# A change to a kernel

A Trainium2 kernel in Tile for eight cores. Each change is traced through the code before it is run; then its result is given, and at the end why.

## The inputs

From the reference program:

~~~python
kernel_name = 'mk_sandwich_d1_jaxref_r4_9863d5'
~~~

The reference program's inputs, by name, type and shape, before any split over the cores:

~~~text
L0_attn_hidden_states: bfloat16 [2, 2048, 1024]
L0_attn_w_qkv: bfloat16 [1536, 1024]
L0_attn_b_qkv: bfloat16 [1536]
L0_attn_w_dense: bfloat16 [1024, 1024]
L0_attn_b_dense: bfloat16 [1024]
L0_ffn_W_base: bfloat16 [1024, 1024]
L0_ffn_b_base: bfloat16 [1024]
L0_ffn_W_router: bfloat16 [8, 1024]
L0_ffn_A: bfloat16 [8, 16, 1024]
L0_ffn_B: bfloat16 [8, 1024, 16]
~~~

## The kernel

This version passes the check below. Parts that the changes do not touch are left out, as marked.

~~~python
import functools
import numpy as np
import ml_dtypes
from concourse import mybir
import concourse.bass as bass
from concourse.masks import make_identity
ACT = mybir.ActivationFunctionType
ALU = mybir.AluOpType
F32 = mybir.dt.float32
BF = mybir.dt.bfloat16
ALL8 = ("core_a", "core_b", "hbm")
EPS = 1e-5
SM_SCALE = 1.0 / 32.0
PACE = 0.46
SAFE_LO, SAFE_HI = 1e-25, 1e25
def input_shard_spec():
    return {
        "L0_attn_hidden_states": ("core_a", None, None),
        "L0_attn_w_qkv": (None, ALL8),
        "L0_attn_w_dense": (None, ("core_a", "core_b")),
        "L0_ffn_W_base": (None, ALL8),
        "L0_ffn_W_router": (None, ALL8),
        "L0_ffn_A": (None, None, ALL8),
        "L0_ffn_B": (None, ALL8, None),
    }
def _rope_table():
    inv = (1.0 / 1000000.0 ** (np.arange(0, 32, 2, dtype=np.float32) / 32)).astype(np.float32)
    d = np.arange(128) % 32
    tab = np.zeros((4, 128, 2, 512), np.float32)
    for c in range(4):
        tok = ((4 * np.arange(8)[:, None] + c) * 64 + np.arange(64)[None, :]).reshape(-1).astype(np.float32)
        ang = (tok[None, :] * inv[d % 16][:, None]).astype(np.float32)
        tab[c, :, 0] = np.cos(ang)
        tab[c, :, 1] = np.where(d < 16, -1.0, 1.0)[:, None] * np.sin(ang)
    return tab.astype(ml_dtypes.bfloat16)
def _consts():
    t = np.zeros((128, 320), np.float32)
    for k in range(128):
        t[k, k] = 1.0
        t[k, 128 + (k ^ 16)] = 1.0
        t[k, 256 + k % 64 + 1 : 320] = -1e30
    return t.astype(ml_dtypes.bfloat16)
def _select():
    t = np.zeros((16, 8, 128), np.float32)
    for g in range(8):
        t[g, g] = 1.0
        t[8 + g, g] = 1.0
    return t.astype(ml_dtypes.bfloat16)
def kernel(tc, ins, outs):
    nc = tc.nc
    x_in = ins["L0_attn_hidden_states"]
    w_qkv, b_qkv = ins["L0_attn_w_qkv"], ins["L0_attn_b_qkv"]
    w_dense, b_dense = ins["L0_attn_w_dense"], ins["L0_attn_b_dense"]
    W_base, b_base = ins["L0_ffn_W_base"], ins["L0_ffn_b_base"]
    W_router, A_in, B_in = ins["L0_ffn_W_router"], ins["L0_ffn_A"], ins["L0_ffn_B"]
    out = outs[0]
    G = [list(range(8))]
    pid_sp = nc.sync.partition_id()
    pid_dv = nc.vector.partition_id()
    rope_dram = nc.inline_tensor(_rope_table(), name="rope_tab")
    const_dram = nc.inline_tensor(_consts(), name="const_tab")
    sel_dram = nc.inline_tensor(_select(), name="sel_tab")
    c_sp = nc.sync.snap(pid_sp % 4)
    c_dv = nc.vector.snap(pid_dv % 4)
    b4_sp = nc.sync.snap(pid_sp // 4 * 4)
    b4_dv = nc.vector.snap(pid_dv // 4 * 4)
    VG = nc.dram_tensor("vgather", [8, 9, 64, 264], BF)
    OB = [nc.dram_tensor("ogather%d" % t, [8, 128, 1024], BF) for t in range(4)]
    with (
        tc.tile_pool(name="const", bufs=1) as cst,
        tc.tile_pool(name="wts", bufs=1) as wts,
        tc.tile_pool(name="work", bufs=2) as wk,
        tc.tile_pool(name="pp", bufs=4) as ppool,
        tc.tile_pool(name="small", bufs=3) as sm,
        tc.tile_pool(name="psS", bufs=2, space=bass.MemoryType.PSUM) as psS,
        tc.tile_pool(name="psV", bufs=2, space=bass.MemoryType.PSUM) as psV,
        tc.tile_pool(name="psO", bufs=2, space=bass.MemoryType.PSUM) as psO,
    ):
        WKV = wts.tile([128, 8, 512], BF, name="WKV")
        WQ = wts.tile([128, 8, 1024], BF, name="WQ")
        WD = wts.tile([128, 8, 1024], BF, name="WD")
        WF = wts.tile([128, 8, 1288], BF, name="WF")
        KG = wts.tile([128, 72, 2, 64], BF, name="KG")
        KGv = KG[:].rearrange("p (r b) h k -> p r b (h k)", r=8)
        FL = wts.tile([128, 8, 16], BF, name="FL")
        shared = [WKV[:], WQ[:], WD[:], WF[:], KG[:], FL[:], VG[:]] + [o[:] for o in OB]
        with tc.collective(replica_groups=G, shared_outs=shared, sems=18) as cc:
            sems = list(cc.sems)
            def bcast(dst, src, pattern, acq):
                s = sems.pop(0)
                inc = cc.remote_dma_broadcast_einops(dst, src, remote_sem=s, repeat=pattern)
                cc.wait_inc(s, inc, acquire=[acq])
            ctab = cst.tile([128, 320], BF, name="ctab")
            ident, perm, cmask = ctab[:, 0:128], ctab[:, 128:256], ctab[:, 256:320]
            w_nat = wts.tile([96, 16, 128], BF, name="w_nat")
            wv = w_qkv[:, :].rearrange("(k e p) f -> p e k f", k=8, e=2)
            wnv = w_nat[:].rearrange("p (k e) f -> p e k f", e=2)
            nc.scalar.dma_start(out=wnv[:, 1], in_=wv[:, 1])
            nc.scalar.dma_start(out=ctab[:], in_=const_dram[:, :])
            nc.scalar.dma_start(out=wnv[:, 0], in_=wv[:, 0])
            brow = cst.tile([12, 128], BF, name="brow")
            bview = b_qkv[:].rearrange("(h k s d) -> h s k d", h=2, k=4, s=6, d=32)
            for h in range(2):
                nc.scalar.dma_start(
                    out=brow[h * 6 : h * 6 + 6, :].rearrange("o (k d) -> o k d", k=4), in_=bview[h]
                )
            bv = cst.tile([1, 256], BF, name="bv")
            nc.scalar.dma_start(
                out=bv[:].rearrange("o (k d) -> o k d", k=8),
                in_=b_qkv[:].rearrange("(o k s d) -> o s k d", o=1, k=8, s=6)[:, 5],
            )
            xt = wts.tile([128, 4, 1024], BF, name="xt")
            xv = x_in[0].rearrange("(t jj c i) f -> c jj i t f", c=4, i=64, jj=2)
            rope = cst.tile([128, 2, 512], BF, name="rope")
            for lo, hi in ((0, 1), (1, 4)):
                for jj in range(2):
                    nc.sync.dma_start(
                        out=xt[jj * 64 : jj * 64 + 64, lo:hi, :],
                        in_=xv[bass.ds(c_sp, 1), jj, :, lo:hi].rearrange("c i t f -> (c i) t f"),
                    )
                if lo == 0:
                    nc.sync.dma_start(
                        out=rope[:], in_=rope_dram[bass.ds(c_sp, 1)].rearrange("c p s t -> (c p) s t")
                    )
            ones1 = cst.tile([1, 128], BF, name="ones1")
            nc.gpsimd.memset(ones1[:], 1.0)
            onesb = cst.tile([128, 128], BF, name="onesb")
            nc.gpsimd.memset(onesb[:], 1.0)
            mhalf = cst.tile([128, 1], F32, name="mhalf")
            nc.gpsimd.memset(mhalf[:], -0.5)
            iota8 = cst.tile([128, 8], F32, name="iota8")
            for e in range(8):
                nc.gpsimd.memset(iota8[:, e : e + 1], float(e))
            zero = cst.tile([64, 264], BF, name="zero")
            nc.gpsimd.memset(zero[:], 0.0)
            nc.gpsimd.memset(KGv[:, :, 0, :], 0.0)
            nc.scalar.dma_start(out=VG[:, 0, :, :].rearrange("r p f -> p r f"), in_=zero[:].unsqueeze(1).broadcast_to([64, 8, 264]))
            def psum_o(dt_, n):
                t_ = psO.tile([128, 512], F32, tag="o", name="po")
                return t_[:].bitcast(dt_)[:, :n] if dt_ != F32 else t_[:, :n]
            def stage(n):
                return wk.tile([128, 1288], BF, tag="stage", name="stage", bufs=3)[:, :n]
            ptw = [None, None]
            for e in (1, 0):
                ptw[e] = psS.tile([128, 1024], F32, tag="S", name="ptw")[:].bitcast(BF)[:, 0:1024]
                for n in range(8):
                    nc.tensor.transpose(ptw[e][:, n * 96 : n * 96 + 96], w_nat[:, 2 * n + e, :], ident[0:96, 0:96])
            ev, od = (p[:, 0:768].rearrange("p (k s d) -> p s k d", k=8, s=3) for p in ptw)
            mkv = stage(512)
            nc.scalar.copy(out=mkv[:, 0:256].rearrange("p (k d) -> p k d", k=8), in_=od[:, 1])
            nc.scalar.copy(out=mkv[:, 256:512].rearrange("p (k d) -> p k d", k=8), in_=od[:, 2])
            bcast(WKV[:], mkv, "R p c -> S p R c", WKV[:])
            mq = stage(1024)
            mqv = mq.rearrange("p (h b k d) -> p b h k d", h=2, b=4, k=4)
            for s in range(4):
                src = (ev[:, s] if s < 3 else od[:, 0]).rearrange("p (h k) d -> p h k d", h=2)
                nc.scalar.copy(out=mqv[:, (s % 2) * 2 + s // 2], in_=src)
            bcast(WQ[:], mq, "R p c -> S p R c", WQ[:])
            biasT = cst.tile([128, 10], F32, name="biasT")
            pt = psum_o(BF, 1024)
            nc.tensor.transpose(pt[:, 0:12], brow[:], ident[0:12, 0:12])
            bsrc = pt[:, 0:12].rearrange("p (h s) -> p h s", h=2)
            for h in range(2):
                nc.vector.tensor_copy(
                    out=biasT[:, 4 * h : 4 * h + 4].rearrange("p (q e) -> p q e", q=2),
                    in_=bsrc[:, h, 0:4].rearrange("p (e q) -> p q e", e=2),
                )
            nc.vector.tensor_copy(out=biasT[:, 8:10], in_=bsrc[:, :, 4])
            def rstd_of(mv):
                r = sm.tile([128, 1], F32, tag="rstd", name="rstd")
                ve = sm.tile([128, 1], F32, tag="ve", name="ve")
                nc.gpsimd.tensor_scalar(out=ve[:], in0=mv[:, 1:2], scalar1=EPS, scalar2=None, op0=ALU.add)
                nc.gpsimd.tensor_tensor(out=r[:], in0=ve[:], in1=mhalf[:], op=ALU.pow)
                return r
            def normed(dst, src):
                st = sm.tile([128, 2, 6], F32, tag="st", name="st")
                mv = sm.tile([128, 2], F32, tag="mv", name="mv")
                for i in range(2):
                    nc.vector.bn_stats(out=st[:, i, :], in_=src[:, i * 512 : i * 512 + 512])
                nc.vector.bn_aggr(out=mv[:], in_=st[:].rearrange("p a b -> p (a b)"))
                r = rstd_of(mv)
                nc.vector.tensor_scalar(
                    out=dst, in0=src, scalar1=mv[:, 0:1], scalar2=r[:], op0=ALU.subtract, op1=ALU.mult
                )
            def transposed(dst, src):
                pt = psum_o(BF, 1024)
                for k in range(8):
                    nc.tensor.transpose(pt[:, k * 128 : k * 128 + 128], src[:, k * 128 : k * 128 + 128], ident)
                nc.vector.tensor_copy(out=dst.rearrange("p k c -> p (k c)"), in_=pt)
            def rope_apply(dst3, ps, bias_cols, nblk, t):
                n = nblk * 128
                qb = wk.tile([128, 512], BF, tag="qb", name="qb")
                nc.vector.tensor_tensor(
                    out=qb[:, :n].rearrange("p (b t) -> p b t", b=nblk),
                    in0=ps.rearrange("p (b t) -> p b t", b=nblk),
                    in1=bias_cols.unsqueeze(2).broadcast_to([128, nblk, 128]),
                    op=ALU.add,
                )
                rot = psum_o(F32, n)
                nc.tensor.matmul(rot, lhsT=perm, rhs=qb[:, :n], start=True, stop=True)
                t1 = wk.tile([128, 512], BF, tag="t1", name="t1")
                t2 = wk.tile([128, 512], BF, tag="t2", name="t2")
                cos = rope[:, 0, t * 128 : t * 128 + 128].unsqueeze(1).broadcast_to([128, nblk, 128])
                sin = rope[:, 1, t * 128 : t * 128 + 128].unsqueeze(1).broadcast_to([128, nblk, 128])
                v3 = lambda a: a[:, :n].rearrange("p (b t) -> p b t", b=nblk)
                nc.vector.tensor_tensor(out=v3(t1), in0=v3(qb), in1=cos, op=ALU.mult)
                nc.vector.tensor_tensor(out=v3(t2), in0=rot.rearrange("p (b t) -> p b t", b=nblk), in1=sin, op=ALU.mult)
                nc.vector.tensor_tensor(
                    out=dst3,
                    in0=t1[:, :n].rearrange("p (b j q) -> p b j q", b=nblk, j=2),
                    in1=t2[:, :n].rearrange("p (b j q) -> p b j q", b=nblk, j=2),
                    op=ALU.add,
                )
            VGf = VG[:, :, :, :].rearrange("r b p f -> (r b) p f")
            src_dv, src_sp = [], []
            for r in range(4):
                for eng, c, b4, dst in ((nc.vector, c_dv, b4_dv, src_dv), (nc.sync, c_sp, b4_sp, src_sp)):
                    if r == 0:
                        dst.append(eng.snap((b4 + c) * 9 + 1))
                    else:
                        dst.append(eng.snap((b4 + (c + r) % 4) * 9 + (c + r) // 4))
            is3 = nc.sync.snap((c_sp + 1) // 4)
            row3 = nc.sync.snap((b4_sp + 3) * 9)
            xnT, Kd, Vd = [], {}, {}
            KX = wts.tile([128, 2, 2, 64], BF, name="KX")
            VX56 = wts.tile([128, 264], BF, name="VX56")
            VX7 = wts.tile([128, 264], BF, name="VX7")
            def norm_x(t):
                xn = wk.tile([128, 1024], BF, tag="xn", name="xn")
                normed(xn[:], xt[:, t, :])
                xT = wts.tile([128, 8, 128], BF, name="xnT%d" % t)
                transposed(xT[:], xn[:])
                xnT.append(xT)
            def piece(t):
                xT = xnT[t]
                kvps = psum_o(F32, 512)
                kps, vps = kvps[:, 0:256], kvps[:, 256:512]
                for h in range(2):
                    for k in range(8):
                        nc.tensor.matmul(
                            kps[:, h * 128 : h * 128 + 128],
                            lhsT=WKV[:, k, h * 128 : h * 128 + 128],
                            rhs=xT[:, k, :],
                            start=(k == 0),
                            stop=(k == 7),
                        )
                    yield 0.44
                for k in range(8):
                    nc.tensor.matmul(vps, lhsT=xT[:, k, :], rhs=WKV[:, k, 256:512], start=(k == 0), stop=False)
                    if k == 3:
                        yield 0.44
                nc.tensor.matmul(vps, lhsT=ones1[:], rhs=bv[:], start=False, stop=True)
                yield 0.6
                kown = wk.tile([128, 2, 2, 64], BF, tag="kown", name="kown")
                rope_apply(kown[:].rearrange("p j h q -> p h j q"), kps, biasT[:, 8:10], 2, t)
                vown = wk.tile([128, 8, 33], BF, tag="vown", name="vown")
                nc.gpsimd.memset(vown[:, :, 32:33], 1.0)
                nc.vector.tensor_copy(out=vown[:, :, 0:32], in_=vps.rearrange("p (k d) -> p k d", k=8))
                kdst = KGv[:, :, 1 + 2 * t : 3 + 2 * t, :].rearrange("p r b f -> p r (b f)")
                bcast(kdst, kown[:].rearrange("p j h q -> p (j h q)"), "R p f -> S p R f", kdst)
                vdst = VG[:, 1 + 2 * t : 3 + 2 * t, :, :].rearrange("r b p f -> r (b p) f")
                bcast(vdst, vown[:].rearrange("p k d -> p (k d)"), "R p f -> S R p f", vdst)
                kd = wts.tile([128, 2, 2, 4, 64], BF, name="Kd%d" % t)
                vd = wts.tile([128, 2, 2, 264], BF, name="Vd%d" % t)
                for r in range(4):
                    nc.vector.tensor_copy(out=kd[:, :, :, r, :], in_=KG[:, bass.ds(src_dv[r] + 2 * t, 2)])
                    nc.sync.dma_start(
                        out=vd[(r % 2) * 64 : (r % 2) * 64 + 64, :, r // 2, :],
                        in_=VGf[bass.ds(src_sp[r] + 2 * t, 2)].rearrange("b p f -> p b f"),
                    )
                for i in range(2):
                    Kd[2 * t + i] = kd[:, i]
                    Vd[2 * t + i] = vd[:, i]
                if t < 2:
                    nc.vector.tensor_copy(
                        out=KX[:, :, t, :],
                        in_=KG[:, bass.ds((b4_dv + 3) * 9 + 2 + 2 * t, 1)].rearrange("p b h k -> p (b h) k"),
                    )
                todo = (
                    ((VX56[0:64], row3 + is3 * 2), (VX56[64:128], row3 + 2), (VX7[0:64], row3 + 2)),
                    ((VX7[64:128], row3 + is3 * 4),),
                )
                for dst, off in todo[t] if t < 2 else ():
                    nc.sync.dma_start(out=dst, in_=VGf[bass.ds(off, 1)].rearrange("b p f -> (b p) f"))
            bd_b = cst.tile([128, 1024], BF, name="bd_b")
            bb_b = cst.tile([128, 1024], BF, name="bb_b")
            def tail_weights():
                wd_nat = wts.tile([128, 8, 2, 64], BF, name="wd_nat")
                h2_sp = nc.sync.snap(pid_sp % 2)
                wdv = w_dense[:, :].rearrange("(n p) (k h d) -> h p n k d", p=128, k=2, h=2)
                for k in range(2):
                    nc.sync.dma_start(
                        out=wd_nat[:, :, k, :], in_=wdv[bass.ds(h2_sp, 1), :, :, k].rearrange("h p n d -> (h p) n d")
                    )
                wb_nat = wts.tile([128, 8, 128], BF, name="wb_nat")
                nc.sync.dma_start(out=wb_nat[:], in_=W_base[:, :].rearrange("(n p) d -> p n d", p=128))
                a_nat = wts.tile([128, 128], BF, name="a_nat")
                nc.sync.dma_start(out=a_nat[:], in_=A_in[:, :, :].rearrange("e r d -> (e r) d"))
                r_nat = wts.tile([8, 128], BF, name="r_nat")
                nc.sync.dma_start(out=r_nat[:], in_=W_router[:, :])
                bb_nat = wts.tile([128, 8, 16], BF, name="bb_nat")
                nc.sync.dma_start(out=bb_nat[:], in_=B_in[:, :, :].rearrange("e o r -> o e r"))
                nc.sync.dma_start(out=bd_b[:], in_=b_dense[:].rearrange("(o f) -> o f", o=1).broadcast_to([128, 1024]))
                nc.sync.dma_start(out=bb_b[:], in_=b_base[:].rearrange("(o f) -> o f", o=1).broadcast_to([128, 1024]))
                md = stage(1024)
                pt = psum_o(BF, 1024)
                for n in range(8):
                    nc.tensor.transpose(
                        pt[:, n * 128 : n * 128 + 128], wd_nat[:, n].rearrange("p k d -> p (k d)"), ident
                    )
                nc.vector.tensor_copy(out=md, in_=pt)
                yield 0.5
                bcast(WD[:], md, "R p f -> S p R f", WD[:])
                mf = stage(1288)
                pt = psum_o(BF, 1024)
                for n in range(8):
                    nc.tensor.transpose(pt[:, n * 128 : n * 128 + 128], wb_nat[:, n], ident)
                nc.vector.tensor_copy(out=mf[:, 0:1024], in_=pt)
                yield 0.5
                pt = psum_o(BF, 1024)
                nc.tensor.transpose(pt[:, 0:128], a_nat[:], ident)
                nc.tensor.transpose(pt[:, 128:136], r_nat[:], ident[0:8, 0:8])
                nc.tensor.transpose(pt[:, 136:264], bb_nat[:].rearrange("p e r -> p (e r)"), ident)
                nc.vector.tensor_copy(out=mf[:, 1024:1288], in_=pt[:, 0:264])
                yield 0.2
                bcast(WF[:], mf, "R p f -> S p R f", WF[:])
            QT = [wts.tile([128, 2, 2, 4, 64], BF, name="QT%d" % t) for t in range(4)]
            def project_q(t):
                for h in range(2):
                    qps = psO.tile([128, 512], F32, tag="o", name="po")
                    for blk in range(4):
                        for k in range(8):
                            nc.tensor.matmul(
                                qps[:, blk * 128 : blk * 128 + 128],
                                lhsT=WQ[:, k, (h * 4 + blk) * 128 : (h * 4 + blk) * 128 + 128],
                                rhs=xnT[t][:, k, :],
                                start=(k == 0),
                                stop=(k == 7),
                            )
                        yield 0.44
                    rope_apply(
                        QT[t][:, :, h].rearrange("p j b q -> p b j q"), qps[:], biasT[:, 4 * h : 4 * h + 4], 4, t
                    )
            PX = [wts.tile([128, 1024], BF, name="PX%d" % u) for u in range(2)]
            REC = wts.tile([128, 16, 8], F32, name="REC")
            ctxT = {}
            def attention(slots, maxima=None):
                todo = []
                step = 0
                def flush(upto):
                    while todo and todo[0][0] <= upto:
                        todo.pop(0)[1]()
                for j in slots:
                    t, jj = j // 2, j % 2
                    if jj == 0:
                        ctxT[t] = wk.tile([128, 8, 128], BF, tag="ctxT", name="ctxT", bufs=4)
                    yield ("slot", j)
                    mrow = maxima(j) if maxima is not None else None
                    for u in range(2):
                        tiles = [(j, 0), (j, 1)] + [(i, a) for i in range(max(0, j - 3), j) for a in range(2)]
                        if j == 5 or j == 7:
                            tiles.append("x")
                        if j == 6:
                            tiles.append("x6")
                        grp = Group(j, u, len(tiles))
                        diag = None
                        for n, tl in enumerate(tiles):
                            if tl == "x6" and mrow is None:
                                part = (PX[u][64:128], VX56[64:128])
                            else:
                                part = scores(j, u, tl, mrow)
                                step += 1
                            last = n == len(tiles) - 1
                            if n == 0:
                                diag = part
                            else:
                                todo.append((step + 2, functools.partial(grp.weigh, *part)))
                            if last:
                                todo.append((step + 2, functools.partial(grp.weigh, *diag)))
                                todo.append((step + 2, grp.normalise))
                                todo.append((step + 3, grp.transpose))
                            flush(step)
                            yield None
                flush(step + 9)
            def scores(j, u, tl, mrow):
                t, jj = j // 2, j % 2
                q = QT[t]
                S = psS.tile([128, 1024], F32, tag="S", name="S")
# ... lines 389 to 394 left out
                for h in range(2):
                    for bk in range(2):
# ... lines 397 to 400 left out
                        if tl == "x" and j == 5 or tl == "x6":
                            mine = slice(64, 128) if tl == "x6" else slice(0, 64)
                            nc.tensor.matmul(o[mine], lhsT=KX[rows, h, 0, :], rhs=rhs, start=True, stop=last)
                            if mrow is None:
                                rhs6 = QT[3][rows, 0, h].rearrange("p b q -> p (b q)")
                                nc.tensor.matmul(o[64:128], lhsT=KX[rows, h, 0, :], rhs=rhs6, start=True, stop=True)
                        elif tl == "x":
                            nc.tensor.matmul(
                                o, lhsT=KX[rows, h].rearrange("p n k -> p (n k)"), rhs=rhs, start=True, stop=last
                            )
                        else:
                            i, a = tl
                            lk = Kd[i][rows, h, 2 * a : 2 * a + 2, :].rearrange("p r k -> p (r k)")
                            nc.tensor.matmul(o, lhsT=lk, rhs=rhs, start=True, stop=last)
                        if mrow is not None:
                            for p in range(2):
                                g = bk * 4 + h * 2 + p
                                nc.tensor.matmul(
                                    S[krows, g * 128 : g * 128 + 128],
                                    lhsT=SEL[0][:, g, krows],
                                    rhs=mrow[u][:],
                                    start=False,
                                    stop=True,
                                    skip_group_check=True,
                                )
                if mrow is not None:
# ... lines 427 to 429 left out
                if tl == "x" and j == 5 and mrow is None:
                    P = PX[u]
                elif tl == (j, 0):
                    P = ppool.tile([128, 1024], BF, tag="Pd", name="Pd", bufs=2)
                else:
                    P = ppool.tile([128, 1024], BF, tag="P", name="P")
# ... lines 436 to 453 left out
            class Group:
                def __init__(self, j, u, count):
                    self.j, self.u, self.count, self.n = j, u, count, 0
                    self.bank = None
                def weigh(self, P, V):
                    if self.bank is None:
                        self.bank = psV.tile([128, 512], F32, tag="acc", name="acc")
# ... lines 461 to 475 left out
                def normalise(self):
                    rec = REC[:, 2 * self.j + self.u, :].unsqueeze(2)
                    nc.vector.reciprocal(out=rec, in_=self.acc[:, :, 32:33])
                    self.cn = wk.tile([128, 8, 32], BF, tag="cn", name="cn")
                    nc.vector.tensor_tensor(
                        out=self.cn[:], in0=self.acc[:, :, 0:32], in1=rec.broadcast_to([128, 8, 32]), op=ALU.mult
                    )
                def transpose(self):
                    t, jj = self.j // 2, self.j % 2
                    pt = self.bank[:, 264:392].bitcast(BF)
                    cf = self.cn[:].rearrange("p g d -> p (g d)")
                    for h in range(2):
                        nc.tensor.transpose(pt[:, h * 128 : h * 128 + 128], cf[:, h * 128 : h * 128 + 128], ident)
                    dst = ctxT[t][:].rearrange("p (h u e) t -> p u h e t", h=2, u=2)[:, self.u]
                    nc.vector.tensor_copy(
                        out=dst[:, :, :, jj * 64 : jj * 64 + 64], in_=pt.rearrange("p (h e q) -> p h e q", h=2, e=2)
                    )
                    done.add((self.j, self.u))
            done, SEL = set(), [None]
            def row_maxima(j):
                t, jj = j // 2, j % 2
                out_ = []
                for u in range(2):
                    mneg = sm.tile([128, 8], F32, tag="mneg", name="mneg")
                    for bk in range(2):
                        rows = slice(32 * (2 * u + bk), 32 * (2 * u + bk) + 32)
                        for h in range(2):
                            for p in range(2):
                                g = bk * 4 + h * 2 + p
                                lq = QT[t][rows, jj, h, 2 * p : 2 * p + 2, :].rearrange("p e q -> p (e q)")
                                S = psS.tile([128, 1024], F32, tag="S", name="S")
# ... lines 507 to 516 left out
                                m2 = sm.tile([128, 2], F32, tag="m2", name="m2")
# ... lines 518 to 531 left out
                    mhl = sm.tile([128, 16], BF, tag="mhl", name="mhl")
# ... lines 533 to 536 left out
                    mT = sm.tile([16, 128], BF, tag="mT", name="mT")
# ... lines 538 to 540 left out
            def post(t, fin, tail=False):
                y = wk.tile([128, 1024], BF, tag="y", name="y")
# ... lines 543 to 553 left out
                yn = wk.tile([128, 1024], BF, tag="yn", name="yn")
                normed(yn[:], y[:])
                x1 = wk.tile([128, 1024], BF, tag="x1", name="x1")
                (nc.vector if tail else nc.gpsimd).tensor_tensor(out=x1[:], in0=yn[:], in1=xt[:, t, :], op=ALU.add)
                xn = wk.tile([128, 1024], BF, tag="xn", name="xn")
                normed(xn[:], x1[:])
                xT = wk.tile([128, 8, 128], BF, tag="x1T", name="x1T")
# ... lines 561 to 568 left out
                lg = sm.tile([128, 8], F32, tag="lg", name="lg")
                nc.vector.tensor_copy(out=lg[:], in_=hp[:, 128:136])
                mx = sm.tile([128, 8], F32, tag="mx", name="mx")
                ix = sm.tile([128, 8], mybir.dt.uint32, tag="ix", name="ix")
                nc.vector.max_with_indices(mx[:], ix[:], lg[:])
                ixf = sm.tile([128, 2], F32, tag="ixf", name="ixf")
                nc.vector.tensor_copy(out=ixf[:], in_=ix[:, 0:2])
                df = sm.tile([128, 1], F32, tag="df", name="df")
                nc.vector.tensor_tensor(out=df[:], in0=mx[:, 1:2], in1=mx[:, 0:1], op=ALU.subtract)
                ee = sm.tile([128, 1], F32, tag="ee", name="ee")
                nc.scalar.activation(out=ee[:], in_=df[:], func=ACT.Exp)
                ep = sm.tile([128, 1], F32, tag="ep", name="ep")
                nc.vector.tensor_scalar(out=ep[:], in0=ee[:], scalar1=1.0, scalar2=0.5, op0=ALU.add, op1=ALU.mult)
                ww = sm.tile([128, 2], F32, tag="ww", name="ww")
                nc.vector.reciprocal(out=ww[:, 0:1], in_=ep[:])
                nc.vector.tensor_tensor(out=ww[:, 1:2], in0=ww[:, 0:1], in1=ee[:], op=ALU.mult)
                g1 = sm.tile([128, 8], F32, tag="g1", name="g1")
                g2 = sm.tile([128, 8], F32, tag="g2", name="g2")
# ... lines 587 to 593 left out
                hw = sm.tile([128, 128], BF, tag="hw", name="hw")
# ... lines 595 to 600 left out
                y2 = wk.tile([128, 1024], BF, tag="y", name="y")
                for n in range(2):
                    ps = psum_o(F32, 512)
                    for k in range(8):
                        nc.tensor.matmul(
                            ps, lhsT=xT[:, k, :], rhs=WF[:, k, n * 512 : n * 512 + 512], start=(k == 0), stop=False
                        )
                        if k % 2:
                            yield 0.44
                    if n == 0:
                        pt = psum_o(BF, 1024)
                        nc.tensor.transpose(pt[:, 0:128], hw[:], ident)
                        hwT = sm.tile([128, 128], BF, tag="hwT", name="hwT")
                        nc.vector.tensor_copy(out=hwT[:], in_=pt[:, 0:128])
                        yield ("gap", 1)
                    nc.tensor.matmul(ps, lhsT=hwT[:], rhs=WF[:, 4 * n : 4 * n + 4, 1160:1288], start=False, stop=True)
                    nc.vector.tensor_tensor(
                        out=y2[:, n * 512 : n * 512 + 512], in0=ps, in1=bb_b[:, n * 512 : n * 512 + 512], op=ALU.add
                    )
                yn = wk.tile([128, 1024], BF, tag="yn", name="yn")
                normed(yn[:], y2[:])
                yield 0.2
                fin.append(wk.tile([128, 1024], BF, tag="fin", name="fin"))
                (nc.vector if tail else nc.gpsimd).tensor_tensor(out=fin[0][:], in0=yn[:], in1=x1[:], op=ALU.add)
            def store(t):
                for b in range(2):
                    ov = out[b].rearrange("(j c i) f -> j c i f", c=4, i=64)
                    for jj in range(2):
                        nc.sync.dma_start(
                            out=ov[2 * t + jj], in_=OB[t][4 * b : 4 * b + 4, jj * 64 : jj * 64 + 64, :]
                        )
            def finish(t, tail=False):
                while not {(2 * t + jj, u) for jj in range(2) for u in range(2)} <= done:
                    yield ("gap", 1)
                fin = []
                yield from post(t, fin, tail)
                bcast(OB[t][:, :, :], fin[0][:], "R p f -> S R p f", OB[t][:, :, :])
                store(t)
            def drain(g):
                for _ in g:
                    pass
            class Thread:
                def __init__(self, *parts):
                    self.parts, self.sleep = list(parts), 0
                def advance(self, keep=0):
                    while len(self.parts) > keep:
                        try:
                            got = next(self.parts[0])
                        except StopIteration:
                            self.parts.pop(0)
                            continue
                        if isinstance(got, tuple):
                            self.sleep = got[1]
                            return None
                        return got
                    return None
            def kv(t):
                norm_x(t)
                yield 0.5
                yield from piece(t)
            order = tc.manual_schedule(engines={mybir.EngineType.PE, mybir.EngineType.Activation})
            order.__enter__()
            drain(kv(0))
            drain(project_q(0))
            drain(kv(1))
            early = Thread(project_q(1), kv(2), project_q(2), kv(3), project_q(3))
            late = Thread(tail_weights(), finish(0), finish(1), finish(2))
            left = {2: 4, 4: 2, 6: 0}
            credit = 0.0
            for got in attention(range(8)):
                if got is not None:
                    if got[1] in left:
                        while len(early.parts) > left[got[1]]:
                            early.sleep = 0
                            early.advance(left[got[1]])
                    continue
                credit = min(credit + PACE, 1.0)
                for th in (early, late):
                    th.sleep -= 1
                for th in (early, late):
                    while credit > 0 and th.sleep <= 0:
                        cost = th.advance()
                        if cost is None:
                            break
                        credit -= cost
            while early.parts or late.parts:
                for th in (early, late):
                    th.advance()
            order.__exit__(None, None, None)
            rr = sm.tile([128, 2], F32, tag="rr", name="rr")
            recf = REC[:].rearrange("p n g -> p (n g)")
            nc.vector.tensor_reduce(out=rr[:, 0:1], in_=recf, axis=mybir.AxisListType.X, op=ALU.min)
            nc.vector.tensor_reduce(out=rr[:, 1:2], in_=recf, axis=mybir.AxisListType.X, op=ALU.max)
            bad = sm.tile([128, 2], BF, tag="bad", name="bad")
            nc.vector.tensor_scalar(
# ... lines 696 to 700 left out
            fps = psum_o(F32, 2)
            nc.tensor.matmul(fps, lhsT=onesb[:], rhs=bad[:], start=True, stop=True)
            fl = sm.tile([128, 16], BF, tag="fl", name="fl")
            nc.gpsimd.memset(fl[:], 0.0)
            nc.vector.tensor_copy(out=fl[:, 0:2], in_=fps)
            bcast(FL[:], fl[:], "R p f -> S p R f", FL[:])
            fsum = sm.tile([128, 1], F32, tag="fsum", name="fsum")
            nc.vector.tensor_reduce(
                out=fsum[:], in_=FL[:].rearrange("p r f -> p (r f)"), axis=mybir.AxisListType.X, op=ALU.add
            )
            flag = sm.tile([128, 1], mybir.dt.int32, tag="flag", name="flag")
            nc.vector.tensor_copy(out=flag[:], in_=fsum[:])
            drain(finish(3, tail=True))
            unsafe = nc.values_load(flag[0:1, 0:1], min_val=0, max_val=4096)
            with tc.If(unsafe > 0):
                SEL[0] = stage(1024)[0:16, :].rearrange("p (g m) -> p g m", g=8)
                nc.sync.dma_start(out=SEL[0], in_=sel_dram[:, :, :])
                VMa, VMb = stage(1024)[0:1, :], stage(1288)[0:1, :]
                VM = [(VMa, VMb)[i // 4][:, (i % 4) * 256 : (i % 4) * 256 + 256] for i in range(8)]
                VMX = VMb[:, 1024:1280]
# ... lines 721 to 734 left out
                for t in range(4):
# ... lines 736 to 740 left out
                    )
                cc.wait_inc(again, total, acquire=[o[:] for o in OB])
                for t in range(4):
                    store(t)
~~~

## The check

Each version is built for the chip and then run in the instruction-level simulator with its race detector on. The run must end, and the outputs must be finite and agree with the reference within bounds. A version can fail by a data race, a semaphore race, a deadlock, NaN or inf, wrong values, a read of memory that it has not written, or a refusal by the build. The simulator fills memory that was never written with NaN and refuses most reads of bytes that still belong to an earlier tile. Tile gives a tile its slot at its first write; tiles of one tag take their slots in the order in which the code first writes them, while other ready work may be reordered; a deadlock over slots is found when the kernel is built.

## Change 1, to the kernel above

~~~diff
--- before.py
+++ after.py
@@ -11,6 +11,7 @@
 ALL8 = ("core_a", "core_b", "hbm")
 EPS = 1e-5
 SM_SCALE = 1.0 / 32.0
+IN_ORDER = {mybir.EngineType.PE, mybir.EngineType.Activation, mybir.EngineType.DVE}
 PACE = 0.46
 SAFE_LO, SAFE_HI = 1e-25, 1e25
 def input_shard_spec():
@@ -84,12 +85,13 @@
         KGv = KG[:].rearrange("p (r b) h k -> p r b (h k)", r=8)
         FL = wts.tile([128, 8, 16], BF, name="FL")
         shared = [WKV[:], WQ[:], WD[:], WF[:], KG[:], FL[:], VG[:]] + [o[:] for o in OB]
-        with tc.collective(replica_groups=G, shared_outs=shared, sems=18) as cc:
+        with tc.collective(replica_groups=G, shared_outs=shared, sems=20) as cc:
             sems = list(cc.sems)
             def bcast(dst, src, pattern, acq):
                 s = sems.pop(0)
                 inc = cc.remote_dma_broadcast_einops(dst, src, remote_sem=s, repeat=pattern)
                 cc.wait_inc(s, inc, acquire=[acq])
+            warm_in = cst.tile([1, 8], F32, name="warm_in")
             ctab = cst.tile([128, 320], BF, name="ctab")
             ident, perm, cmask = ctab[:, 0:128], ctab[:, 128:256], ctab[:, 256:320]
             w_nat = wts.tile([96, 16, 128], BF, name="w_nat")
@@ -98,30 +100,26 @@
             nc.scalar.dma_start(out=wnv[:, 1], in_=wv[:, 1])
             nc.scalar.dma_start(out=ctab[:], in_=const_dram[:, :])
             nc.scalar.dma_start(out=wnv[:, 0], in_=wv[:, 0])
-            brow = cst.tile([12, 128], BF, name="brow")
-            bview = b_qkv[:].rearrange("(h k s d) -> h s k d", h=2, k=4, s=6, d=32)
-            for h in range(2):
-                nc.scalar.dma_start(
-                    out=brow[h * 6 : h * 6 + 6, :].rearrange("o (k d) -> o k d", k=4), in_=bview[h]
-                )
-            bv = cst.tile([1, 256], BF, name="bv")
-            nc.scalar.dma_start(
-                out=bv[:].rearrange("o (k d) -> o k d", k=8),
-                in_=b_qkv[:].rearrange("(o k s d) -> o s k d", o=1, k=8, s=6)[:, 5],
-            )
+            nc.vector.memset(warm_in[:], 0.0)
+            nc.scalar.activation(out=warm_in[:], in_=warm_in[:], func=ACT.Exp)
             xt = wts.tile([128, 4, 1024], BF, name="xt")
             xv = x_in[0].rearrange("(t jj c i) f -> c jj i t f", c=4, i=64, jj=2)
-            rope = cst.tile([128, 2, 512], BF, name="rope")
-            for lo, hi in ((0, 1), (1, 4)):
+            def load_x(lo, hi):
                 for jj in range(2):
                     nc.sync.dma_start(
                         out=xt[jj * 64 : jj * 64 + 64, lo:hi, :],
                         in_=xv[bass.ds(c_sp, 1), jj, :, lo:hi].rearrange("c i t f -> (c i) t f"),
                     )
-                if lo == 0:
-                    nc.sync.dma_start(
-                        out=rope[:], in_=rope_dram[bass.ds(c_sp, 1)].rearrange("c p s t -> (c p) s t")
-                    )
+            load_x(0, 1)
+            brow = cst.tile([12, 128], BF, name="brow")
+            bview = b_qkv[:].rearrange("(h k s d) -> h s k d", h=2, k=4, s=6, d=32)
+            for h in range(2):
+                nc.sync.dma_start(out=brow[h * 6 : h * 6 + 6, :].rearrange("o (k d) -> o k d", k=4), in_=bview[h])
+            bv = cst.tile([1, 256], BF, name="bv")
+            nc.sync.dma_start(
+                out=bv[:].rearrange("o (k d) -> o k d", k=8),
+                in_=b_qkv[:].rearrange("(o k s d) -> o s k d", o=1, k=8, s=6)[:, 5],
+            )
             ones1 = cst.tile([1, 128], BF, name="ones1")
             nc.gpsimd.memset(ones1[:], 1.0)
             onesb = cst.tile([128, 128], BF, name="onesb")
@@ -134,12 +132,17 @@
             zero = cst.tile([64, 264], BF, name="zero")
             nc.gpsimd.memset(zero[:], 0.0)
             nc.gpsimd.memset(KGv[:, :, 0, :], 0.0)
-            nc.scalar.dma_start(out=VG[:, 0, :, :].rearrange("r p f -> p r f"), in_=zero[:].unsqueeze(1).broadcast_to([64, 8, 264]))
             def psum_o(dt_, n):
                 t_ = psO.tile([128, 512], F32, tag="o", name="po")
                 return t_[:].bitcast(dt_)[:, :n] if dt_ != F32 else t_[:, :n]
             def stage(n):
                 return wk.tile([128, 1288], BF, tag="stage", name="stage", bufs=3)[:, :n]
+            order = tc.manual_schedule(engines=IN_ORDER)
+            order.__enter__()
+            def warm(n):
+                ps = psS.tile([128, 1024], F32, tag="S", name="warm")
+                for _ in range(n):
+                    nc.tensor.matmul(ps[:, 0:320], lhsT=ident, rhs=ctab[:], start=True, stop=True)
             ptw = [None, None]
             for e in (1, 0):
                 ptw[e] = psS.tile([128, 1024], F32, tag="S", name="ptw")[:].bitcast(BF)[:, 0:1024]
@@ -148,14 +151,22 @@
             ev, od = (p[:, 0:768].rearrange("p (k s d) -> p s k d", k=8, s=3) for p in ptw)
             mkv = stage(512)
             nc.scalar.copy(out=mkv[:, 0:256].rearrange("p (k d) -> p k d", k=8), in_=od[:, 1])
-            nc.scalar.copy(out=mkv[:, 256:512].rearrange("p (k d) -> p k d", k=8), in_=od[:, 2])
+            nc.vector.tensor_copy(out=mkv[:, 256:512].rearrange("p (k d) -> p k d", k=8), in_=od[:, 2])
             bcast(WKV[:], mkv, "R p c -> S p R c", WKV[:])
             mq = stage(1024)
-            mqv = mq.rearrange("p (h b k d) -> p b h k d", h=2, b=4, k=4)
-            for s in range(4):
-                src = (ev[:, s] if s < 3 else od[:, 0]).rearrange("p (h k) d -> p h k d", h=2)
-                nc.scalar.copy(out=mqv[:, (s % 2) * 2 + s // 2], in_=src)
-            bcast(WQ[:], mq, "R p c -> S p R c", WQ[:])
+            mqv = mq.rearrange("p (h b k d) -> p h b k d", h=2, b=4, k=4)
+            for h in range(2):
+                for s in range(4):
+                    srcq = (ev[:, s] if s < 3 else od[:, 0]).rearrange("p (h k) d -> p h k d", h=2)
+                    nc.scalar.copy(out=mqv[:, h, (s % 2) * 2 + s // 2], in_=srcq[:, h])
+                wq = WQ[:, :, h * 512 : h * 512 + 512]
+                bcast(wq, mq[:, h * 512 : h * 512 + 512], "R p c -> S p R c", wq)
+            rope = cst.tile([128, 2, 512], BF, name="rope")
+            for dst in (rope[0:1, 0, 0:1], xt[0:1, 1, 0:1], xt[64:65, 1, 0:1], zero[0:1, 0:1]):
+                nc.vector.tensor_scalar(out=dst, in0=mkv[0:1, 0:1], scalar1=0.0, scalar2=None, op0=ALU.mult)
+            nc.sync.dma_start(out=rope[:], in_=rope_dram[bass.ds(c_sp, 1)].rearrange("c p s t -> (c p) s t"))
+            load_x(1, 4)
+            nc.sync.dma_start(out=VG[:, 0, :, :].rearrange("r p f -> p r f"), in_=zero[:].unsqueeze(1).broadcast_to([64, 8, 264]))
             biasT = cst.tile([128, 10], F32, name="biasT")
             pt = psum_o(BF, 1024)
             nc.tensor.transpose(pt[:, 0:12], brow[:], ident[0:12, 0:12])
@@ -187,7 +198,7 @@
                 for k in range(8):
                     nc.tensor.transpose(pt[:, k * 128 : k * 128 + 128], src[:, k * 128 : k * 128 + 128], ident)
                 nc.vector.tensor_copy(out=dst.rearrange("p k c -> p (k c)"), in_=pt)
-            def rope_apply(dst3, ps, bias_cols, nblk, t):
+            def rope_apply(dst3, ps, bias_cols, nblk, t, first=False):
                 n = nblk * 128
                 qb = wk.tile([128, 512], BF, tag="qb", name="qb")
                 nc.vector.tensor_tensor(
@@ -196,8 +207,10 @@
                     in1=bias_cols.unsqueeze(2).broadcast_to([128, nblk, 128]),
                     op=ALU.add,
                 )
+                yield ("gap", 1)
                 rot = psum_o(F32, n)
                 nc.tensor.matmul(rot, lhsT=perm, rhs=qb[:, :n], start=True, stop=True)
+                yield 0.22
                 t1 = wk.tile([128, 512], BF, tag="t1", name="t1")
                 t2 = wk.tile([128, 512], BF, tag="t2", name="t2")
                 cos = rope[:, 0, t * 128 : t * 128 + 128].unsqueeze(1).broadcast_to([128, nblk, 128])
@@ -228,9 +241,12 @@
             def norm_x(t):
                 xn = wk.tile([128, 1024], BF, tag="xn", name="xn")
                 normed(xn[:], xt[:, t, :])
+                yield ("gap", 4)
                 xT = wts.tile([128, 8, 128], BF, name="xnT%d" % t)
                 transposed(xT[:], xn[:])
                 xnT.append(xT)
+                yield 0.5
+                yield ("gap", 1)
             def piece(t):
                 xT = xnT[t]
                 kvps = psum_o(F32, 512)
@@ -251,15 +267,16 @@
                         yield 0.44
                 nc.tensor.matmul(vps, lhsT=ones1[:], rhs=bv[:], start=False, stop=True)
                 yield 0.6
-                kown = wk.tile([128, 2, 2, 64], BF, tag="kown", name="kown")
-                rope_apply(kown[:].rearrange("p j h q -> p h j q"), kps, biasT[:, 8:10], 2, t)
                 vown = wk.tile([128, 8, 33], BF, tag="vown", name="vown")
                 nc.gpsimd.memset(vown[:, :, 32:33], 1.0)
                 nc.vector.tensor_copy(out=vown[:, :, 0:32], in_=vps.rearrange("p (k d) -> p k d", k=8))
+                kown = wk.tile([128, 2, 2, 64], BF, tag="kown", name="kown")
+                yield from rope_apply(kown[:].rearrange("p j h q -> p h j q"), kps, biasT[:, 8:10], 2, t)
                 kdst = KGv[:, :, 1 + 2 * t : 3 + 2 * t, :].rearrange("p r b f -> p r (b f)")
                 bcast(kdst, kown[:].rearrange("p j h q -> p (j h q)"), "R p f -> S p R f", kdst)
                 vdst = VG[:, 1 + 2 * t : 3 + 2 * t, :, :].rearrange("r b p f -> r (b p) f")
                 bcast(vdst, vown[:].rearrange("p k d -> p (k d)"), "R p f -> S R p f", vdst)
+            def gather(t):
                 kd = wts.tile([128, 2, 2, 4, 64], BF, name="Kd%d" % t)
                 vd = wts.tile([128, 2, 2, 264], BF, name="Vd%d" % t)
                 for r in range(4):
@@ -338,7 +355,7 @@
                                 stop=(k == 7),
                             )
                         yield 0.44
-                    rope_apply(
+                    yield from rope_apply(
                         QT[t][:, :, h].rearrange("p j b q -> p b j q"), qps[:], biasT[:, 4 * h : 4 * h + 4], 4, t
                     )
             PX = [wts.tile([128, 1024], BF, name="PX%d" % u) for u in range(2)]
@@ -378,7 +395,7 @@
                             if last:
                                 todo.append((step + 2, functools.partial(grp.weigh, *diag)))
                                 todo.append((step + 2, grp.normalise))
-                                todo.append((step + 3, grp.transpose))
+                                todo.append((step + 4, grp.transpose))
                             flush(step)
                             yield None
                 flush(step + 9)
@@ -655,15 +672,18 @@
                         return got
                     return None
             def kv(t):
-                norm_x(t)
-                yield 0.5
+                yield from norm_x(t)
                 yield from piece(t)
-            order = tc.manual_schedule(engines={mybir.EngineType.PE, mybir.EngineType.Activation})
-            order.__enter__()
-            drain(kv(0))
+                yield ("gap", 7)
+                gather(t)
+            warm(10)
+            drain(norm_x(0))
+            warm(8)
+            drain(piece(0))
+            warm(16)
             drain(project_q(0))
-            drain(kv(1))
-            early = Thread(project_q(1), kv(2), project_q(2), kv(3), project_q(3))
+            gather(0)
+            early = Thread(kv(1), project_q(1), kv(2), project_q(2), kv(3), project_q(3))
             late = Thread(tail_weights(), finish(0), finish(1), finish(2))
             left = {2: 4, 4: 2, 6: 0}
             credit = 0.0
~~~

### Trace

1. The hunks in diff order.
- `IN_ORDER` adds DVE to the manually ordered engines.
- `sems=20` replaces 18, and `warm_in` is a new const tile.
- `brow`/`bv` loads move to SP. `load_x` is split. `warm_in` gets a memset and an Exp.
- The VG zero store moves later. The manual schedule opens early. `warm(n)` writes psS tag "S".
- Half of `mkv` is copied on DVE. WQ goes out in two broadcasts. Four one-element DVE writes hold back the `rope`, `xt` and VG DMAs.
- `rope_apply`, `norm_x` and `kv` gain yields and gaps, and `gather` is split from `piece`.
- `grp.transpose` moves from step+3 to step+4.
- `kv(1)` joins `early`. `left = {2: 4, 4: 2, 6: 0}` stays as it was.

2. Semaphores. Popped by `bcast`: WKV 1, WQ 2, K and V 2x4 = 8, WD and WF 2, OB 4, FL 1. That is 18. The fallback's `again` is on left-out lines; if it takes one, the total is 19, within 20. The old count on the same reckoning was 17+1 = 18, matching the old constant. Closed.

3. New operands. `warm_in` is memset before the Exp, so it is written first. `warm` multiplies `ident` by `ctab[:]`, N=320 fp32 = 1280 bytes, one bank; `ctab` comes from a DMA issued before. The 1e30 entries stay finite, and nobody reads the result. The one-element `tensor_scalar` reads `mkv[0:1, 0:1]`, already written by the scalar copy, and writes SBUF bf16. The following DMAs overwrite `rope` and `xt[:, 1:4]` as tracked write-after-write. `zero` was memset and gets another zero, then feeds the VG store. `brow` and `bv` are loaded under the same names before the transpose and the bias matmul. Each is legal.

4. Can psO (two slots) deadlock now that `late` interleaves with `early`? `late` can hold `ps` and then ask for `pt` in `post`. It runs only when `early` sleeps or is empty, because `early` spends all positive credit first. `early` sleeps at gap 4 (before `transposed` allocates), gap 1 after it (drained), gap 1 in `rope_apply` (the `qb` add is already the last read of `qps`, and `vown` is copied before `kps` is used), and gap 7 (nothing open). So `early` holds no psO tile across a sleep. `ps` + `pt` is two. `early` resuming beside an open `ps` needs one, and `rot` takes the slot that the preceding add frees. No cycle shows in the printed lines.

5. psV. For j=0, u=0 the last tile is step 2: weigh at 4, transpose at 6. For u=1: weigh at 6, transpose at 8. `todo` is FIFO, so each bank finishes before the next one starts. Two slots suffice.

6. Does every slot find its Q and K? Slot 2 forces `early` from 6 parts to 4 (`kv(1)`, `project_q(1)` done), and slot 4 to 2 (`kv(2)`, `project_q(2)` done). Slots 0 and 1 use `gather(0)` and QT[0], drained before. K, V and `QT[t]` for the slot's own t are therefore met. One reader uses a different t: at `tl == "x" and j == 5` with `mrow is None`, `rhs6 = QT[3][rows, 0, h].rearrange("p b q -> p (b q)")`. QT[3] is written only by `project_q(3)`, which `left` forces only at slot 6. Slot 5 depends on pacing alone.

7. Trips available. Tiles per u: j=0 2, j=1 4, j=2 6, j=3 8, j=4 8, j=5 9 with "x" last. Between the slot-4 force and the u=0 "x" scores there are 16 + 8 = 24 pacing trips at 0.46. In the old code `kv(3)` cost 0.5+3x0.44+0.6 = 2.42 and `project_q(3)` 3.52, together 5.94 or about 13 trips, with no gap, so `late` could not take credit. That met slot 5.

8. New costs: `kv(3)` 2.64 with gaps 4, 1, 1, 7; `project_q(3)` 8x0.44 + 2x0.22 = 3.96 with two gaps of 1. Total 6.60, over 14 trips, plus gaps of 4 and 7 in which `late` may spend. First, was `kv(3)` started before slot 4? Slots 2 and 3 give 28 trips for `kv(2)` + `project_q(2)`. Trip 1 reaches gap 4. On trip 4 the last transpose of slot 1 (step 12+4 = 16) completes `done` for t=0, so `late` enters `post(0)` and can spend the saved credit. With `late` charging about 0.44 a yield: trip 5 pays 0.5, trip 6 the gap, trips 7 to 10 the K/V yields, 11 the rope gap, 12 pays 0.22, 13 reaches gap 7. Trip 20 resumes, trips 20 to 23 do h=0, 24 the gap, 25 rot and the next block, 26 to 28 the rest of h=1. On that charge the second rope remains, so slot 4 forces it and `kv(3)` is untouched.

9. Same run after slot 4: `finish(0)` is unfinished or `finish(1)` ready at trip 4, since slots 2 and 3 are then done, so `late` again consumes the gaps. On the same charge gap 7 ends at trip 20, and at trip 24 `project_q(3)` is only at its first `rope_apply` gap. The final add into QT[3] for h=0 comes at about trip 25 and for h=1 later still. With `late` idle throughout this stretch, the sums are: trip 17 resume with credit 1.0, h=0 rot at 20, h=1 done at 23, last add at 24. That is exactly just in time.

10. Is `late` idle? Some `post` yields are left out, so its exact load is unknown. The printed part alone charges 8x0.44 + 0.2 per `finish`. A steal before trip 5 or 17 takes about 1.3 of saved credit, near three trips. That passes 24. An idle `late` in slots 2 and 3 would give `kv(3)` a head start of some four trips, but `post(0)` is ready there at trip 4.

11. Consequence: the "x" matmul for j=5, u=0 is written in program order before any write of QT[3]. Tile orders a read after writes already traced, so nothing supplies that data. The tile has no bytes of its own yet; the read meets memory never written or another tile's.

12. Weighing. Semaphores, operands, PSUM slots and K/V gathers close. The riskiest access, `rhs6` on QT[3] at slot 5, has lost its pacing margin to the gaps and to `late`, while `left` still forces it only at slot 6. It is fixed at trace time, the same on every schedule. The expected failure is a read of unwritten QT[3]; the residual doubt is the unseen yields in `post`.

Verdict before the run: it reads memory that it has not written, or goes out of bounds (chance of passing: 14 in 100).

### Result

The version read memory that it had not written, or went out of bounds.

~~~text
concourse.bass_interp.WorkerFailure: Worker process crashed during simulation: 8 (exit code 1)
Worker 8 raised RuntimeError: Attempt to read data for sbuf tensor QT3_226 (id: 35) accessed memory that's uninitialized
~~~

## Trying a fix

Step 6 found this fault: `QT3_226` in the message is `QT[3]`, read by `rhs6` in slot 5 before `project_q(3)` wrote it. The repair must empty `early` before slot 5's scores are written. The key 6 in `left` becomes 5, which covers slots 6 and 7 too.

~~~diff
--- before.py
+++ after.py
@@ -686,5 +686,5 @@
             early = Thread(kv(1), project_q(1), kv(2), project_q(2), kv(3), project_q(3))
             late = Thread(tail_weights(), finish(0), finish(1), finish(2))
-            left = {2: 4, 4: 2, 6: 0}
+            left = {2: 4, 4: 2, 5: 0}
             credit = 0.0
             for got in attention(range(8)):
~~~

`attention` yields `("slot", 5)` before its first score, and the loop then runs `kv(3)` and `project_q(3)` to their ends, so both halves of `QT[3]` precede `rhs6`. The forced stretch may run beside one open `ps` of `late`; `early` needs one further psO slot at a time, as in the earlier forced stretches. No semaphore, tile or byte is added. The remaining risk is a later fault that the crash hid, or an open tile on left-out lines. Chance of passing: 86 in 100.

The patched version passed the check.

The run bears out that the writes of `QT[3]` came too late for slot 5's read, and shows that no later fault was hidden; it does not show what the left-out `post` yields cost. The patched version was not run on a chip. The patch cures the fault by writing the data before its read. It gives up the pacing of any remaining `kv(3)` and `project_q(3)` work across slot 5. The read itself needs only the `jj` = 0 part of `QT[3]`, and only before the "x" scores, so the patch forces somewhat more than the read needs.

## Why change 1 failed

Tile can order a read only after writes already placed before it in the traced program, so the writes that a read needs must be placed before it, in whichever slot the reader stands. In the passing kernel only pacing protected this read: 5.94 of cost without gaps needed at most about 13 of the 24 trips. On a chip the garbage would go into rows 64 to 127 of `PX[u]`, which slot 6 weighs as "x6".

The trace in hindsight. Steps 6 and 7 decided it, and they hold: forced completion came at slot 6, and 24 trips lay between slot 4's start and the read. The sums 5.94 and 6.60, the gaps and the idle-`late` end at trip 24 hold on a recount. The trip tables in steps 8 and 9 rest on "With `late` charging about 0.44 a yield", since part of `post` is left out; step 10 admits this. The failing run showed that the margin was lost, and the patched version passed once the force came at slot 5. Neither shows whether the h=0 half of `QT[3]` had been written by the read, so step 11's "before any write of QT[3]" stays a guess; one unwritten half is enough.

To carry over. When a change adds yields, gaps or costs to hand-paced generator threads, list every tile read outside its own slot and check that its writes still come ahead of the first read: by a forced drain, or by pacing recounted with the new costs and gaps.
